# A change to a kernel

A Trainium2 kernel in raw Bass. Each change is traced through the code before it is run; then its result is given, and at the end why.

## The inputs

From the reference program:

~~~python
kernel_name = 'mk_xattn_ffn_d4_seqx_r4_7d67ff'
~~~

The reference program's inputs, by name, type and shape:

~~~text
x: float32 [8, 256, 256]
ctx_1024: float32 [8, 256, 256]
mask_BxS2_bk0: bool [8, 256]
L0_xattn_rms_scale: float32 [256]
L0_xattn_q_w: float32 [4, 256, 64]
L0_xattn_kv_w: float32 [2, 1, 256, 64]
L0_xattn_out_w: float32 [4, 64, 256]
L0_ffn_Wg: float32 [256, 8]
L0_ffn_W1: float32 [8, 256, 512]
L0_ffn_b1: float32 [8, 512]
L0_ffn_W2: float32 [8, 512, 256]
L0_ffn_b2: float32 [8, 256]
L1_xattn_Wq: float32 [256, 256]
L1_xattn_bq: float32 [256]
L1_xattn_Wk: float32 [256, 256]
L1_xattn_bk: float32 [256]
L1_xattn_Wv: float32 [256, 256]
L1_xattn_bv: float32 [256]
L1_xattn_Wo: float32 [256, 256]
L1_xattn_bo: float32 [256]
L1_ffn_gate_W: float32 [256, 8]
L1_ffn_gate_b: float32 [8]
L1_ffn_W1: float32 [8, 256, 512]
L1_ffn_b1: float32 [8, 512]
L1_ffn_W2: float32 [8, 512, 256]
L1_ffn_b2: float32 [8, 256]
L1_ffn_ln_gamma: float32 [256]
L1_ffn_ln_beta: float32 [256]
L2_xattn_ig_kernel: float32 [768, 4]
L2_xattn_ig_bias: float32 [4]
L2_xattn_fg_kernel: float32 [768, 4]
L2_xattn_fg_bias: float32 [4]
L2_xattn_outnorm_weight: float32 [4, 64]
L2_ffn_W_r: float32 [256, 256]
L2_ffn_W_k: float32 [256, 256]
L2_ffn_W_v: float32 [256, 256]
L2_ffn_mu_r: float32 [256]
L2_ffn_mu_k: float32 [256]
L3_xattn_Wq: float32 [256, 256]
L3_xattn_bq: float32 [256]
L3_xattn_Wk: float32 [256, 256]
L3_xattn_bk: float32 [256]
L3_xattn_Wv: float32 [256, 256]
L3_xattn_bv: float32 [256]
L3_xattn_Wo: float32 [256, 256]
L3_xattn_bo: float32 [256]
L3_ffn_router_w: float32 [8, 256]
L3_ffn_router_b: float32 [8]
L3_ffn_W: float32 [8, 256, 512]
L3_ffn_V: float32 [8, 256, 512]
L3_ffn_W_out: float32 [8, 512, 256]
~~~

## The kernel

This version passes the check below. Parts that the changes do not touch are left out, as marked.

~~~python
from contextlib import ExitStack
import numpy as np
import concourse.bass as bass
from concourse import mybir
F32 = mybir.dt.float32
BF16 = mybir.dt.bfloat16
I32 = mybir.dt.int32
U32 = mybir.dt.uint32
U8 = mybir.dt.uint8
ALU = mybir.AluOpType
ACT = mybir.ActivationFunctionType
AX = mybir.AxisListType
P = 128
B, S, D = 8, 256, 256
TPB = S // P
# ... lines 16 to 18 left out
E, H = 8, 512
HC = H // P
R = 128
TILES = 2 * B * S // R + E
CAPACITY = 512
CONST = {}
# ... lines 25 to 27 left out
    CONST[_name] = (_at, _at + _width)
    _at += _width
CONSTS = _at
PRIMED = 1
MINUS_ONES = float(np.array([0xBF80BF80], np.uint32).view(np.float32)[0])
def prime(eng, *sems):
    for sem in sems:
        eng.sem_inc(sem, PRIMED)
# ... lines 36 to 41 left out
    def sem(n):
        made.append(nc.alloc_semaphore(name + n))
        return made[-1]
    return sem
class Chain:
    def __init__(self, eng, sem, base=0):
        self.eng, self.sem, self.base, self.n = eng, sem, base, 0
    def __call__(self, ins):
        self.n += 1
        ins.then_inc(self.sem, 1)
        self.eng.wait_ge(self.sem, self.base + self.n)
def bcast(ap, n):
    return ap.unsqueeze(2).to_broadcast([ap.shape[0], ap.shape[1], n])
def layer_norm_stats(vector, X, stats, moments, var_eps, stats_done, ready, eps=LN_EPS):
# ... lines 56 to 84 left out
def after(eng, sem, count):
    if count > 0:
        eng.wait_ge(sem, count)
def mha_block(nc, G, layer, ctx_t, rt):
    HEADS, DH = 16, D // 16
# ... lines 90 to 93 left out
    X, PS, name = G.X, G.PS, layer + "_"
    w, vec, w_landed = G.weights["w_" + layer], G.weights["v_" + layer], G.landed[layer]
    with ExitStack() as ctx:
        sb = lambda n, shape, dt=F32: ctx.enter_context(nc.sbuf_tensor(name + n, shape, dt))
        sem = semaphores(nc, ctx, name)
# ... lines 99 to 128 left out
        block = ctx.enter_context(nc.Block())
# ... lines 130 to 132 left out
        def _(sync):
            for b in range(B):
                after(sync, v_done, b - 1)
                sync.dma_start(ctxT[:, b % 2, :, :], ctx_t[b].rearrange("(c p) n -> p c n", p=P)).then_inc(ctx_landed[b % 2], 16)
        @block.gpsimd
        def _(pool):
            layer_norm_root(pool, G, rstd, var_eps, var_ready, rstd_ready)
            pool.wait_ge(rstd_ready, 1)
            pool.wait_ge(w_landed, 16 * 2)
            for b in range(B + 3):
                if b < B:
                    after(pool, xT_done, b)
                    for i in range(TPB):
                        t = TPB * b + i
                        ins = pool.tensor_scalar(xn[:, i, :], X[:, t, :], moments[:, t, 0:1], rstd[:, t:t + 1],
                                                 ALU.subtract, ALU.mult)
                    ins.then_inc(xn_ready, 1)
                    pool.wait_ge(xn_ready, b + 1)
                    x = X[:, TPB * b:TPB * (b + 1), :]
                    pool.tensor_tensor(x, x, bo.unsqueeze(1).to_broadcast([P, TPB, D]), ALU.add).then_inc(bo_added, 1)
                if b >= 4:
                    rt.root(pool, b - 4)
                    rt.normalize(pool, b - 4)
                if b >= 5:
                    rt.scatter(pool, b - 5)
        @block.scalar
        def _(act):
# ... lines 160 to 221 left out
        def _(vector):
            if G.moments_made:
                vector.sem_inc(var_ready, 1)
# ... lines 225 to 240 left out
            def maximum(n):
                g = n // 4
                _, p, row = place(n % HEADS)
# ... lines 244 to 294 left out
        def _(pe):
# ... lines 296 to 325 left out
            def project_v(b):
                to = ps_q if b else ps_o
# ... lines 328 to 462 left out
REGION = CAP_TILES * R
SPARE = E * REGION
TOKENS = B * S
ROW = D + 8
TOK, TO, SHARE = D, D + 1, D + 2
LATER = 2 * ROW
class Dispatch:
    def __init__(self, nc, G, ctx, name, layer, joint, capacity=None):
        sb = lambda n, shape, dt=F32: ctx.enter_context(nc.sbuf_tensor(name + n, shape, dt))
        sem = semaphores(nc, ctx, name)
        self.G, self.joint, self.capacity = G, joint, capacity
# ... lines 474 to 482 left out
        self.expert = sb("expert", [P, NT, 2])
# ... lines 484 to 490 left out
        self.tiles, self.tiles_i = sb("tiles", [P, self.W, E]), sb("tiles_i", [P, self.W, E], I32)
        self.first = sb("first", [P, self.W, E])
        self.bounds = sb("bounds", [P, self.W, 3, E], I32)
# ... lines 494 to 501 left out
        self.padded = [[sem(f"padded{n}{e}_") for e in range(E)] for n in range(self.W)]
# ... lines 503 to 528 left out
    def normalize(self, eng, b):
        eng.wait_ge(self.rstd_ready, b + 1)
# ... lines 531 to 534 left out
    def turn(self, pe, b):
        to = self.turned_in[b % len(self.turned_in)]
# ... lines 537 to 551 left out
        at, n = {"rank": (0, TPB * self.W * E), "total": (64, self.W * E)}[part]
        return self.counts_in[:, at:at + n]
    def route(self, pe, b):
        to = self.small(b, "logits")
# ... lines 556 to 562 left out
    def choose(self, vector, b):
# ... lines 564 to 579 left out
        self.chain(vector, vector.tensor_copy(self.expert[:, pair, :], self.best_at[:, pair, 0:2]))
        self.chain(vector, vector.tensor_tensor(self.chosen[:, q, :, 0:2, :],
                                                self.G.const("iota").unsqueeze(1).unsqueeze(1).to_broadcast([P, TPB, 2, E]),
                                                self.expert[:, pair, :].unsqueeze(3).to_broadcast([P, TPB, 2, E]), ALU.is_equal))
# ... lines 584 to 589 left out
    def count(self, pe, b):
        which = slice(2, 3) if self.joint else slice(0, 2)
        of = lambda t: self.chosen[:, b % 2, t, which, :].rearrange("p k e -> p (k e)")
        n = self.W * E
        rank, total = self.small(b, "rank"), self.small(b, "total")
        before, ones = self.G.const("before"), self.G.const("ones")
        pe.wait_ge(self.chosen_ready, b + 1)
        after(pe, self.placed, b)
        pe.matmul(rank[:, 0:n], before, of(0), start=True, stop=True)
        pe.matmul(rank[:, n:2 * n], before, of(1), start=True, stop=False)
        pe.matmul(rank[:, n:2 * n], ones, of(0), start=False, stop=True)
        pe.matmul(total, ones, of(0), start=True, stop=False)
        pe.matmul(total, ones, of(1), start=False, stop=True).then_inc(self.counted, 1)
    def place(self, vector, b):
# ... lines 604 to 617 left out
        if self.joint:
            vector.tensor_copy(self.src[:, pair, TO:TO + 1], self.expert[:, pair, 0:1])
        else:
            second = self.slot[:, pair, 1:2]
            vector.tensor_scalar(self.src[:, pair, TO:TO + 1], second, 2.0, 1.0, ALU.mult, ALU.add)
# ... lines 623 to 628 left out
    def scatter(self, pool, b):
        pool.wait_ge(self.placed, b + 1)
        for t in (TPB * b, TPB * b + 1):
            for k in range(2):
                rows = self.G.rows[0 if self.joint or k == 0 else 1]
                pool.indirect_dma_start(rows[:, :], bass.IndirectOffsetOnAxis(self.slots[:, t, k:k + 1], 0),
# ... lines 635 to 638 left out
    def rows(self, n):
        rows = self.G.rows[n]
        return rows.rearrange("(n k) d -> n (k d)", k=2) if n else rows
    def bound(self, vector):
        chain = lambda ins: self.chain(vector, ins)
        region = self.G.const("region").unsqueeze(1).to_broadcast([P, self.W, E])
        tiles, first = self.tiles[:, :, :], self.first[:, :, :]
        vector.wait_ge(self.counts_read, B)
        vector.tensor_copy(self.bounds[:, :, 2, :], self.running[:, :, :]).then_inc(self.ends_ready, 1)
        chain(vector.tensor_tensor(tiles, self.running[:, :, :], region, ALU.subtract))
        if self.capacity:
            chain(vector.tensor_scalar(tiles, tiles, float(self.capacity), None, ALU.min))
        chain(vector.tensor_scalar(tiles, tiles, float(R - 1), 1.0 / R, ALU.add, ALU.mult))
        chain(vector.tensor_scalar(self.tiles_i[:, :, :], tiles, -0.498, None, ALU.add))
        chain(vector.tensor_scalar(tiles, self.tiles_i[:, :, :], 1.0, None, ALU.max))
        for k in range(self.W):
            ins = vector.tensor_tensor_scan(self.first[:, k, :], self.G.const("ones")[:, 0:E], self.tiles[:, k, :], 0.0,
                                            ALU.mult, ALU.add)
        chain(ins)
        vector.tensor_copy(self.bounds[:, :, 0, :], first)
        chain(vector.tensor_tensor(first, first, tiles, ALU.subtract))
        chain(vector.scalar_tensor_tensor(out=tiles, in0=region, scalar=1.0 / R, in1=first, op0=ALU.mult, op1=ALU.subtract))
        vector.tensor_copy(self.bounds[:, :, 1, :], tiles).then_inc(self.bounds_ready, 1)
# ... lines 662 to 677 stand in the diff
    WB = 3
    HALVES = ((0, 1), (2, 3))
    X, PS = G.X, G.PS
    with ExitStack() as ctx:
        sb = lambda m, shape, dt=F32: ctx.enter_context(nc.sbuf_tensor(name + m, shape, dt))
        sem = semaphores(nc, ctx, name)
        routed = rt.routed
        rt.in_banks([PS[0], PS[1]], [PS[2], PS[3]], PS[4])
        up = [[sb(f"up{q}{i}", [P, DC, H]) for i in range(UP)] for q in range(WB)]
        down = [sb(f"down{q}", [P, HC, D]) for q in range(WB)]
# ... lines 688 to 695 stand in the diff
        share, kept = sb("share", [P, 2, NT]), sb("kept", [P, NT, 2])
        took = sb("took", [P, NT, 2, D])
        gamma_beta = sb("gamma_beta", [P, 2, D])
# ... lines 699 to 702 left out
        shifted, weight_ready, share_s = sem("shifted"), sem("weight_ready"), sem("shares")
        took_landed = [sem(f"took{t}_landed") for t in range(NT)]
        added, stats_done = [sem("first_added"), sem("both_added")], sem("stats_done")
        z_ready, z_root, scaled, gained, out_stored = sem("z_ready"), sem("z_root"), sem("scaled"), sem("gained"), sem("out_stored")
        shifted_x = sem("shifted_x")
# ... lines 708 to 715 stand in the diff
        def each_expert(ends, body):
            for e in range(E):
                body(e, ends[e - 1] if e else 0, ends[e])
            return ends[-1]
# ... lines 720 to 725 stand in the diff
            pool.tensor_tensor(took[:, pair, 1, :], took[:, pair, 1, :],
                               gamma_beta[:, 0, :].unsqueeze(1).to_broadcast([P, TPB, D]), ALU.mult).then_inc(gained, 1)
# ... lines 728 to 777 left out
        @block.sync
        def _(sync):
            if biases is not None:
                sync.dma_start(b1[:, :, :].rearrange("p e c -> p (e c)"), biases[0]).then_inc(biases_landed, 16)
                sync.dma_start(b2[:, :, :].rearrange("p e d -> p (e d)"), biases[1]).then_inc(biases_landed, 16)
            if BOOST:
                sync.dma_start(gamma_beta[:, :, :].rearrange("p i d -> p (i d)"), affine).then_inc(affine_landed, 16)
            sync.wait_ge(rt.ends_ready, 1)
            rt.pad(sync, 0, pads[0], (0,))
            sync.wait_ge(rt.bounds_ready, 1)
            for p, at in enumerate(passes):
                prime(sync, at.x_landed)
# ... lines 790 to 797 stand in the diff
                    sync.wait_ge(rt.padded[p][e], 16)
                    rows = rows_of(sync, p, e) if e else first
                    with sync.Fori(lo, hi) as j:
                        sync.wait_ge(at.xT_ready, PRIMED + j)
                        sync.dma_start(xt[:, 0:width[p]], rows(j)).then_inc(at.x_landed, 16)
# ... lines 803 to 809 stand in the diff
                    continue
                sync.dma_start(took[:, t, :, :].rearrange("p k d -> p (k d)"),
                               G.yout[2 * P * t:2 * P * (t + 1), :].rearrange("(p k) d -> p (k d)", k=2)).then_inc(took_landed[t], 16)
# ... lines 813 to 818 left out
            sync.wait_ge(passes[-1].x_landed, PRIMED + 16 * count + 16)
            sync.sem_inc(went_on, 1)
# ... lines 821 to 827 stand in the diff
                rt.scatter(pool, B - 1)
            else:
# ... lines 830 to 832 left out
                    if step >= 3:
                        rt.scatter(pool, step - 3)
# ... lines 835 to 864 stand in the diff
                    pool.wait_ge(z_ready, b + 1)
                    pool.tensor_tensor(z_rstd[:, pair], z_var[:, pair], G.mhalf(TPB), ALU.pow).then_inc(z_root, 1)
# ... lines 867 to 869 left out
        @block.scalar
        def _(act):
# ... lines 872 to 878 left out
            for b in range(routed, B):
                rt.turned(act, b)
                if BOOST:
                    rt.weigh(act, b)
            act.wait_ge(rt.ends_ready, 1)
            rt.pad(act, 0, pads[0], range(1, 5))
            if not BOOST:
# ... lines 886 to 890 left out
            for p, at in enumerate(passes):
                prime(act, at.gate_ready)
                if not GLU:
                    prime(act, at.hT_ready[0])
                ends = ends_of(act, p)
                def expert(e, lo, hi):
                    n = E * p + e
                    if n + WB - 1 < E * len(passes):
                        if e:
                            act.wait_ge(at.y_done, PRIMED + lo)
                        elif p:
                            act.wait_ge(passes[0].y_done, PRIMED + count)
                        load(n + WB - 1)
                    with act.Fori(lo, hi) as j:
# ... lines 905 to 909 left out
                        else:
                            for m in HALVES[0]:
                                ins = act.activation(hT[:, m, :], ps_h[0][:, m * R:(m + 1) * R], ACT.Relu,
                                                     bias=b1[:, e, m:m + 1])
                            ins.then_inc(at.hT_ready[0], 1)
# ... lines 915 to 928 stand in the diff
                    if 1 <= step <= B:
                        rt.normalize(vector, step - 1)
                    if 2 <= step <= B + 1:
                        rt.choose(vector, step - 2)
                    if step >= 3:
                        rt.place(vector, step - 3)
# ... lines 935 to 941 stand in the diff
                                     ALU.subtract).then_inc(shifted, 1)
            if capacity:
                shares(vector.scalar_tensor_tensor(out=kept[:, :, :], in0=rt.expert[:, :, :], scalar=-float(REGION),
                                                   in1=rt.slot[:, :, :], op0=ALU.mult, op1=ALU.add))
                shares(vector.tensor_scalar(kept[:, :, :], kept[:, :, :], float(capacity), None, ALU.is_lt))
            def share_out():
                vector.wait_ge(weight_ready, 1)
                shares(vector.tensor_reduce(total[:, :], weight[:, :, :] if over_all else weight[:, :, 0:2], AX.X, ALU.add))
                shares(vector.reciprocal(total[:, :], total[:, :]))
                for k in range(2):
                    ins = vector.tensor_tensor(share[:, k, :], weight[:, :, k], total[:, :], ALU.mult)
                shares(ins)
                if capacity:
                    for k in range(2):
                        ins = vector.tensor_tensor(share[:, k, :], share[:, k, :], kept[:, :, k], ALU.mult)
                    shares(ins)
            if not GLU:
                vector.wait_ge(biases_landed, 32)
            for p, at in enumerate(passes):
                prime(vector, at.xT_ready, at.hT_ready[1], at.y_ready, at.gated, at.marked, at.based, at.summed)
                if GLU:
                    prime(vector, at.hT_ready[0])
                ends = ends_of(vector, p)
# ... lines 965 to 968 left out
                def marked(j):
                    vector.wait_ge(at.x_landed, PRIMED + 16 * j + 16)
                    vector.tensor_copy(marks[:, bass.ds(j, 1), :].rearrange("p o k -> p (o k)"), xt[:, TOK:TOK + 4]).then_inc(at.marked, 1)
                    if p:
                        based(j)
                def based(j):
                    if not isinstance(j, int):
                        vector.wait_ge(at.y_ready, PRIMED + j - 1)
                    vector.scalar_tensor_tensor(out=base[:, bass.ds(j % 2, 1), :].rearrange("p o d -> p (o d)"),
                                                in0=xt[:, ROW:ROW + D], scalar=xt[:, SHARE:SHARE + 1], in1=xt[:, 0:D],
                                                op0=ALU.mult, op1=ALU.add).then_inc(at.based, 1)
                marked(0)
                xT_of(0)
                if not BOOST:
                    share_out()
                def expert(e, lo, hi):
                    with vector.Fori(lo, hi) as j:
                        if GLU:
                            flat = lambda a: a[:, :, :].rearrange("p c r -> p (c r)")
                            vector.wait_ge(at.gate_ready, PRIMED + j + 1)
                            vector.wait_ge(at.y_done, PRIMED + j)
# ... lines 990 to 992 left out
                            for i, (m, _) in enumerate(HALVES):
                                part = flat(hT)[:, m * R:(m + 2) * R]
                                vector.tensor_tensor(part, ps_h[0][:, m * R:(m + 2) * R], part, ALU.mult).then_inc(at.hT_ready[i], 1)
                        else:
                            if p:
                                marked(j + 1)
                            vector.wait_ge(at.h_done, PRIMED + 2 * j + 2)
                            for m in HALVES[1]:
                                ins = vector.tensor_scalar(hT[:, m, :], ps_h[1][:, (m - 2) * R:(m - 1) * R],
                                                           b1[:, e, m:m + 1], 0.0, ALU.add, ALU.max)
                            ins.then_inc(at.hT_ready[1], 1)
# ... lines 1004 to 1030 stand in the diff
                combine(vector)
        @block.tensor
        def _(pe):
            pe.wait_ge(rt.w_landed, 32)
            if routed:
                rt.count(pe, B - 2)
                rt.turn(pe, B - 1)
                rt.route(pe, B - 1)
                rt.count(pe, B - 1)
            for step in () if routed else range(1, B + 4):
# ... lines 1041 to 1044 left out
                if 3 <= step <= B + 2:
                    rt.count(pe, step - 3)
            pe.wait_ge(rt.bounds_ready, 1)
            for p, at in enumerate(passes):
                prime(pe, at.xT_done, at.h_done, at.y_done)
                ends = ends_of(pe, p)
                def transposes(j):
                    pe.wait_ge(at.x_landed, PRIMED + 16 * j + 16)
                    pe.wait_ge(at.xT_ready, PRIMED + j)
                    for c in range(DC):
                        to = ps_t[:, c * R:(c + 1) * R]
                        if p:
                            pe.matmul(to, xt[:, c * P:(c + 1) * P], G.const("ident"), start=True, stop=False)
                            ins = pe.matmul(to, xt[:, ROW + c * P:ROW + (c + 1) * P], half[:, :], start=False, stop=True)
                        else:
                            ins = pe.transpose(to, xt[:, c * P:(c + 1) * P], G.const("ident"))
                    ins.then_inc(at.xT_done, 1)
                transposes(0)
                def expert(e, lo, hi):
# ... lines 1064 to 1066 left out
                    with pe.Fori(lo, hi) as j:
                        pe.wait_ge(at.xT_ready, PRIMED + j + 1)
                        for i in reversed(range(UP)):
                            for m in range(HC):
                                into = ps_h[i][:, m * R:(m + 1) * R] if GLU else ps_h[m // 2][:, m % 2 * R:(m % 2 + 1) * R]
# ... lines 1072 to 1077 left out
                        pe.wait_ge(at.y_ready, PRIMED + j)
                        for i, half in enumerate(HALVES):
                            pe.wait_ge(at.hT_ready[i], PRIMED + j + 1)
                            for m in half:
                                ins = pe.matmul(ps_y[:, 0:D], hT[:, m, :], down[q][:, m, :], start=m == 0, stop=m == HC - 1)
                        ins.then_inc(at.y_done, 1)
                each_expert(ends, expert)
def l0_ffn(nc, G, a):
    with ExitStack() as ctx:
        rt = Dispatch(nc, G, ctx, "r0_", "route0", True)
# ... lines 1088 to 1091 left out
    rt.routed = B - 1
def l1(nc, G, a):
    with ExitStack() as ctx:
        rt = Dispatch(nc, G, ctx, "r1_", "route1", False)
# ... lines 1096 to 1099 left out
        rt = Dispatch(nc, G, ctx, "r3_", "route3", True, CAPACITY)
# ... lines 1101 to 1105 left out
def l0_attention(nc, G, a):
    HEADS, DH = 4, 64
# ... lines 1108 to 1111 left out
    X, PS, name = G.X, G.PS, "a0_"
    with ExitStack() as ctx:
        sb = lambda n, shape, dt=F32: ctx.enter_context(nc.sbuf_tensor(name + n, shape, dt))
        sem = semaphores(nc, ctx, name)
# ... lines 1116 to 1146 left out
        block = ctx.enter_context(nc.Block())
        @block.gpsimd
        def _(pool):
            step = Chain(pool, root_s)
            half = G.mhalf(NT)
            pool.wait_ge(var_ready, 1)
            step(pool.tensor_tensor(rstd[:, :], var_eps[:, :], half, ALU.pow))
            step(pool.tensor_tensor(xf[:, :], rstd[:, :], rstd[:, :], ALU.mult))
            step(pool.tensor_tensor(xf[:, :], xf[:, :], moments[:, :, 1], ALU.mult))
            step(pool.tensor_scalar(xf[:, :], xf[:, :], RMS_EPS, None, ALU.add))
            step(pool.tensor_tensor(xf[:, :], xf[:, :], half, ALU.pow))
            pool.tensor_tensor(xf[:, :], xf[:, :], rstd[:, :], ALU.mult).then_inc(root_ready, 1)
            pool.wait_ge(c_sq_ready, 1)
            pool.tensor_tensor(cf[:, :], c_sq[:, :], half, ALU.pow).then_inc(root_ready, 1)
        @block.scalar
        def _(act):
            prime(act, xnT_ready, v_ready, prob_ready)
            def x_turned(b, q):
                act.wait_ge(xT_done, PRIMED + b + 1)
                act.wait_ge(v_done, PRIMED + b)
                act.copy(xnT[:, :, :].rearrange("p c s -> p (c s)"), ps_x[:, :])
                act.copy(cnT[:, :, :].rearrange("p c s -> p (c s)"), ps_q[:, :]).then_inc(xnT_ready, 1)
            def values(b, q):
                act.wait_ge(v_done, PRIMED + b + 1)
                if not isinstance(b, int) or b >= 2:
                    act.wait_ge(pv_done, PRIMED + GB * (b - 1))
                act.copy(vaug[:, q, :, 0:DH], ps_q[:, 0:TPB * DH].rearrange("p (k v) -> p k v", v=DH)).then_inc(v_ready, 1)
            def exponents(b, q, g, before):
                if isinstance(b, int) and b == B:
                    return
                act.wait_ge(max_ready, PRIMED + GB * b + g + 1)
                if before is not None or g >= 2:
                    act.wait_ge(probT_done, PRIMED + GB * b + g - 1)
                for i in range(2):
                    ins = act.activation(prob[:, g % 2, i, :], masked[:, g % 2, i, :], ACT.Exp,
                                         bias=nmax[:, g % 2, i:i + 1], scale=-1.0)
                ins.then_inc(prob_ready, 1)
            act.wait_ge(G.mask_landed, 16)
            act.copy(kept[:, :, :], G.mask[:, :, :]).then_inc(kept_ready, 1)
            act.wait_ge(ones_ready, 1)
            over_batches(act, {1: x_turned, 3: values}, exponents, GB, {})
        @block.vector
        def _(vector):
# ... lines 1190 to 1254 left out
            def pair(b, q, g, before):
                if not isinstance(b, int) or b < B:
# ... lines 1257 to 1260 left out
                    vector.tensor_tensor(m, ps_s[:, :].rearrange("p (h s) -> p h s", s=S),
                                         floor[:, bass.ds(b, 1), :].to_broadcast([P, 2, S]), ALU.max).then_inc(masked_ready, 1)
# ... lines 1263 to 1281 left out
        def _(pe):
# ... lines 1283 to 1377 left out
def l2_attention(nc, G, a):
    HEADS, DH = 4, 64
# ... lines 1380 to 1383 left out
    X, PS, name = G.X, G.PS, "a2_"
    BIG = 3.0e38
    with ExitStack() as ctx:
        sb = lambda n, shape, dt=F32: ctx.enter_context(nc.sbuf_tensor(name + n, shape, dt))
        sem = semaphores(nc, ctx, name)
# ... lines 1389 to 1419 left out
        block = ctx.enter_context(nc.Block())
        @block.sync
        def _(sync):
            sync.dma_start(ctxT[:, :, :, :].rearrange("p b c s -> p (b c) s"),
                           a["ctxT"].rearrange("b (c p) s -> p (b c) s", p=P)).then_inc(ctx_landed, 16)
        @block.gpsimd
        def _(pool):
# ... lines 1427 to 1468 left out
        def _(act):
            prime(act, decay_ready, square_ready)
            act.wait_ge(abs_ready, 1)
            act.activation(soft[:, :, :], soft[:, :, :], ACT.Exp, scale=-1.0).then_inc(act_s, 1)
            act.wait_ge(act_s, 1)
            act.activation(soft[:, :, :], soft[:, :, :], ACT.Ln, bias=1.0).then_inc(soft_ready, 1)
            act.wait_ge(cols_done, 1)
            rows_of = lambda i: ps_c[:, i * NT * HEADS:(i + 1) * NT * HEADS]
            act.activation(cols[:, 1, :, :].rearrange("p t n -> p (t n)"), rows_of(1), ACT.Exp, scale=-1.0)
            act.mul(cols[:, 0, :, :].rearrange("p t n -> p (t n)"), rows_of(0), -1.0).then_inc(cols_ready, 1)
            def exponents(b, q, n, before):
                if isinstance(b, int) and b == B:
                    return
                act.wait_ge(expo_ready, PRIMED + HEADS * b + n + 1)
                if before is not None or n >= 2:
                    act.wait_ge(cT_ready, PRIMED + HEADS * b + n - 1)
                act.activation(decay[:, n % 2, :], expo[:, n % 2, :], ACT.Exp).then_inc(decay_ready, 1)
            def squares(b, q):
                act.wait_ge(h_ready, PRIMED + b + 1)
                act.activation(square[:, :, :], h[:, :, :], ACT.Square).then_inc(square_ready, 1)
            over_batches(act, {}, exponents, HEADS, {1: squares})
        @block.vector
        def _(vector):
# ... lines 1492 to 1502 left out
            def x_turned(b):
                vector.wait_ge(xT_done, PRIMED + b + 1)
                vector.tensor_copy(xnT[:, bass.ds(b, 1), :, :].rearrange("p o c s -> p (o c s)"), ps_x[:, :]).then_inc(xnT_ready, 1)
# ... lines 1506 to 1581 left out
            def variance(b, q):
# ... lines 1583 to 1586 left out
                vector.sem_inc(chain_s, 1)
# ... lines 1588 to 1592 left out
        def _(pe):
# ... lines 1594 to 1675 left out
def l2_ffn(nc, G, a):
    X, PS, name = G.X, G.PS, "f2_"
    with ExitStack() as ctx:
        sb = lambda n, shape, dt=F32: ctx.enter_context(nc.sbuf_tensor(name + n, shape, dt))
        sem = semaphores(nc, ctx, name)
# ... lines 1681 to 1696 left out
        block = ctx.enter_context(nc.Block())
        @block.sync
        def _(sync):
            for i in range(3):
                sync.dma_start(w[:, i, :, :], a["w_mix"][i].rearrange("(c p) n -> p c n", p=P)).then_inc(landed, 16)
            sync.dma_start(mu[:, :, :].rearrange("p i c -> p (i c)"), a["mu_mix"]).then_inc(landed, 16)
        @block.gpsimd
        def _(pool):
            layer_norm_root(pool, G, rstd, var_eps, var_ready, rstd_ready)
        @block.scalar
        def _(act):
            prime(act, xnT_ready, relu_s, act_ready, recep_ready)
            act.wait_ge(zero_ready, 1)
            def x_turned(b, q):
                act.wait_ge(xT_done, PRIMED + b + 1)
                act.wait_ge(mixed_ready, PRIMED + 2 * b)
                act.copy(xnT[:, q, :, 1:S + 1], PS[q][:, :].rearrange("p (c s) -> p c s", s=S)).then_inc(xnT_ready, 1)
            def body(b, q, more):
                act.wait_ge(k_done, PRIMED + b + 1)
                act.wait_ge(v_done, PRIMED + b)
                k = act_k[:, q, :, :].rearrange("p c s -> p (c s)")
                act.activation(k, PS[2 + q][:, :], ACT.Relu).then_inc(relu_s, 1)
                act.wait_ge(relu_s, PRIMED + b + 1)
                act.activation(k, k, ACT.Square).then_inc(act_ready, 1)
                if more:
                    x_turned(b + 1, 1 - q)
                act.wait_ge(r_done, PRIMED + b + 1)
                act.activation(recep[:, q, :, :].rearrange("p k d -> p (k d)"), PS[4 + q][:, :],
                               ACT.Sigmoid).then_inc(recep_ready, 1)
            x_turned(0, 0)
            one_ahead(act, body)
        @block.vector
        def _(vector):
            prime(vector, step_s, out_s, added, xn_ready, mixed_ready)
            vector.memset(xnT[:, :, :, 0:1], 0.0).then_inc(zero_ready, 1)
            layer_norm_stats(vector, X, stats, moments, var_eps, stats_done, var_ready)
            vector.wait_ge(landed, 16 * 4)
            vector.wait_ge(rstd_ready, 1)
            def mix(b, q):
                vector.wait_ge(xT_done, PRIMED + b)
                for k in range(TPB):
                    ins = vector.tensor_scalar(xn[:, q, k, :], X[:, TPB * b + k, :], moments[:, TPB * b + k, 0:1],
                                               rstd[:, bass.ds(TPB * b + k, 1)], ALU.subtract, ALU.mult)
                ins.then_inc(xn_ready, 1)
                vector.wait_ge(xnT_ready, PRIMED + b + 1)
                before, now = xnT[:, q, :, 0:S], xnT[:, q, :, 1:S + 1]
                vector.tensor_tensor(step_x[:, :, :], now, before, ALU.subtract).then_inc(step_s, 1)
                vector.wait_ge(step_s, PRIMED + b + 1)
                if not isinstance(b, int) or b >= 2:
                    vector.wait_ge(r_done, PRIMED + b - 1)
                for i in (1, 0):
                    for c in range(DC):
                        ins = vector.scalar_tensor_tensor(out=mixed[:, q, i, c, :], in0=step_x[:, c, :],
                                                          scalar=mu[:, i, c:c + 1], in1=before[:, c, :],
                                                          op0=ALU.mult, op1=ALU.add)
                    ins.then_inc(mixed_ready, 1)
            def body(b, q, more):
                if more:
                    mix(b + 1, 1 - q)
                vector.wait_ge(recep_ready, PRIMED + b + 1)
                vector.wait_ge(v_done, PRIMED + b + 1)
                vector.wait_ge(added, PRIMED + b)
                vector.tensor_tensor(out[:, :, :], PS[6 + q][:, :].rearrange("p (k d) -> p k d", d=D),
                                     recep[:, q, :, :], ALU.mult).then_inc(out_s, 1)
                vector.wait_ge(out_s, PRIMED + b + 1)
                x = X[:, bass.ds(TPB * b, TPB), :]
                vector.tensor_tensor(x, x, out[:, :, :], ALU.add).then_inc(added, 1)
            mix(0, 0)
            one_ahead(vector, body)
        @block.tensor
        def _(pe):
            prime(pe, xT_done, k_done, r_done, v_done)
# ... lines 1769 to 1805 left out
class Shared:
    def __init__(self, X, consts, PS):
        self.X, self.consts, self.PS = X, consts, PS
    def const(self, name):
        lo, hi = CONST[name]
        return self.consts[:, lo:hi]
# ... lines 1812 to 1820 left out
def build(nc, a, out):
    x_rows = a["x"].rearrange("b (k p) d -> p (b k) d", p=P)
    out_rows = out.rearrange("b (k p) d -> p (b k) d", p=P)
    with ExitStack() as ctx:
        X = ctx.enter_context(nc.sbuf_tensor("X", [P, NT, D], F32))
        consts = ctx.enter_context(nc.sbuf_tensor("consts", [P, CONSTS], F32))
        PS = [ctx.enter_context(nc.psum_tensor(f"bank{i}", [P, 512], F32)) for i in range(8)]
        x_landed = ctx.enter_context(nc.semaphore("x_landed"))
        stored = ctx.enter_context(nc.semaphore("stored"))
        G = Shared(X, consts, PS)
        G.moments_made = False
        G.stats = ctx.enter_context(nc.sbuf_tensor("x_stats", [P, NT, 6], F32))
        G.moments = ctx.enter_context(nc.sbuf_tensor("x_moments", [P, NT, 2], F32))
        G.var_eps = ctx.enter_context(nc.sbuf_tensor("x_var_eps", [P, NT], F32))
        G.mask = ctx.enter_context(nc.sbuf_tensor("mask", [P, B, S], U8))
        G.mask_landed = ctx.enter_context(nc.semaphore("mask_landed"))
        G.context = ctx.enter_context(nc.sbuf_tensor("context", [P, NT, D], F32))
        G.context_landed = ctx.enter_context(nc.semaphore("context_landed"))
        G.weights, G.landed = {}, {}
        for layer, parts in KEPT.items():
            G.landed[layer] = ctx.enter_context(nc.semaphore(f"weights_{layer}_landed"))
# ... lines 1842 to 1862 stand in the diff
                    if len(shape) == 3:
                        to, source = to[:, :, :, :].rearrange("p i c n -> p (i c) n"), source.rearrange("i (c p) n -> p (i c) n", p=P)
                    elif len(shape) == 2:
                        to, source = to[:, :, :], source.rearrange("(c p) n -> p c n", p=P)
                    else:
                        to = to[:, :]
                    eng.dma_start(to, source).then_inc(G.landed[layer], 16)
            @block.scalar
            def _(act):
                act.dma_start(G.context[:, :, :], a["ctx"].rearrange("b (k p) d -> p (b k) d", p=P)).then_inc(G.context_landed, 16)
                act.dma_start(G.mask[:, :, :].rearrange("p b s -> p (b s)"), a["kept"].to_broadcast([P, B * S])).then_inc(G.mask_landed, 16)
            @block.sync
            def _(sync):
                sync.dma_start(X[:, :, :], x_rows).then_inc(x_landed, 16)
                sync.dma_start(consts[:, :], a["consts"]).then_inc(x_landed, 16)
                for layer in KEPT:
                    keep(sync, layer)
                sync.wait_ge(x_landed, 32)
        for layer in LAYERS:
            layer(nc, G, a)
        with nc.Block() as block:
            @block.sync
            def _(sync):
                if not G.out_written:
                    sync.dma_start(out_rows, X[:, :, :]).then_inc(stored, 16)
                    sync.wait_ge(stored, 16)
                sync.wait_ge(G.context_landed, 16)
                sync.wait_ge(G.mask_landed, 16)
                for layer, parts in KEPT.items():
                    sync.wait_ge(G.landed[layer], 16 * len(parts))
# ... lines 1893 to 1900 left out
def constants():
    c = np.zeros((P, CONSTS), np.float32)
    def put(name, value):
        lo, hi = CONST[name]
        c[:, lo:hi] = value
# ... lines 1906 to 1912 left out
    put("pads", np.concatenate([2 * TOKENS + p, np.full((P, 1), -1), 2 * (SPARE + p) + 1], axis=1))
# ... lines 1914 to 1928 left out
    for q, at in (("q", S), ("k", 0)):
        angle = np.arange(at, at + S, dtype=np.float32)[None, :] / scale[row % (HEAD // 2)][:, None]
        by = np.float32(-(HEAD ** -0.5) if q == "q" else 1.0)
# ... lines 1932 to 1934 left out
def kernel(**inputs):
# ... lines 1936 to 1939 left out
    rows = lambda a: np.broadcast_to(a.reshape(1, -1), (P, a.size))
    chunks = lambda a: T(a.reshape(-1, P))
    cat = lambda *a: np.ascontiguousarray(np.concatenate(a, axis=1))
    laid = {"x": i["x"], "consts": constants(), "ctx": i["ctx_1024"],
# ... lines 1944 to 1950 left out
    for n in "13":
        part = lambda m: by_feature(i[f"L{n}_xattn_{m}"]) if m[1] in "qk" else i[f"L{n}_xattn_{m}"]
        laid["w_mha" + n] = np.stack([T(part("W" + m)) for m in "qkvo"])
        laid["v_mha" + n] = cat(apart(part("bq"), 0), apart(part("bk"), -1), rows(part("bv")), rows(part("bo")))
# ... lines 1955 to 1988 left out
~~~

## The check

Each version is built for the chip and then run in the instruction-level simulator with its race detector on. The run must end, and the outputs must be finite and agree with the reference within bounds. A version can fail by a data race, a semaphore race, a deadlock, NaN or inf, wrong values, a read of memory that it has not written, or a refusal by the build. The simulator fills memory that was never written with NaN and refuses most reads of bytes that still belong to an earlier tile. The race detector takes semaphore waits and drains, with what follows from them, as order. Queue order serves between TensorE's matmuls and transposes, except in the row-tile case below; on another engine it does not order a compute instruction's write after an earlier compute instruction's read, whatever the distance. It also counts as data races, when nothing orders them, two engines on one PSUM bank and 32-partition quadrant, reads included; two matmuls from different row tiles of one tiling mode into one bank and quadrant; and two Pool instructions in which different Q7 cores both read or both write the same 16 partitions, the cores being counted from each operand's start partition. A wait on an engine's compute instruction covers its earlier compute instructions. Most reads of SBUF or PSUM bytes last written under another tensor's name are refused, padding included.

## Change 1, to the kernel above

~~~diff
--- before.py
+++ after.py
@@ -662,16 +662,16 @@
     def pad(self, eng, n, pads, experts):
         for e in experts:
             at = eng.value_load(self.bounds[0:1, n, 2, e:e + 1], min_val=0, max_val=SPARE - R)
-            eng.dma_start(self.rows(n)[bass.ds(at, R), :], pads[:, :]).then_inc(self.padded[n][e], 16)
+            eng.dma_start(self.rows(n)[bass.ds(at, R), :], pads[e % 2][:, :]).then_inc(self.padded[n][e], 16)
 class Pass:
     def __init__(self, sem, p):
         s = lambda n: sem(f"{n}{p}_")
         self.x_landed, self.xT_done, self.xT_ready = s("x_landed"), s("xT_done"), s("xT_ready")
         self.h_done, self.hT_ready = s("h_done"), [s("hT0_ready"), s("hT1_ready")]
         self.gate_ready, self.gated = s("gate_ready"), s("gated")
-        self.y_done, self.y_ready, self.stored = s("y_done"), s("y_ready"), s("stored")
+        self.y_done, self.y_ready, self.stored = s("y_done"), s("y_ready"), [s("stored0"), s("stored1")]
         self.based, self.summed = s("based"), s("summed")
-        self.marked, self.taken = s("marked"), s("taken")
+        self.marked = s("marked")
 def moe_block(nc, G, name, rt, weights, biases, capacity=None, over_all=True, affine=None, out_rows=None):
     GLU, BOOST = biases is None, affine is not None
     UP = len(weights) - 1
@@ -688,8 +688,7 @@
         b1, b2 = sb("b1", [P, E, HC]), sb("b2", [P, E, D])
         xt, xT = sb("xt", [P, LATER if BOOST else ROW]), sb("xT", [P, DC, R])
         hT, gate = sb("hT", [P, HC, R]), sb("gate", [P, HC, R])
-        y, z, sent = sb("y", [P, ROW]), sb("z", [P, D]), sb("sent", [P, ROW])
-        sent_to = sb("sent_to", [P, 1], U32)
+        y, z, y2 = sb("y", [P, 2, ROW]), sb("z", [P, 2, D]), sb("y2", [P, D])
         half, base = sb("half", [P, P]), sb("base", [P, 2, D])
         marks, to = sb("marks", [P, TILES + 1, 4]), sb("to", [P, 2], U32)
         weight, total = sb("weight", [P, NT, 8]), sb("total", [P, NT])
@@ -708,8 +707,9 @@
         went_on = sem("went_on")
         ps_t, ps_y, ps_h = PS[4], PS[5], [PS[6], PS[7]]
         passes = [Pass(sem, p) for p in range(2 if BOOST else 1)]
-        pads = [G.pads[1], G.pads[0]] if BOOST else [G.pads[0][:, 0:ROW]]
         width = [ROW, LATER]
+        pads = [[sb(f"pad{p}{k}", [P, width[p]]) for k in range(2)] for p in range(len(passes))]
+        zeroed = sem("zeroed")
         block = ctx.enter_context(nc.Block())
         def ends_of(eng, p):
             return [eng.value_load(rt.bounds[0:1, p, 0, e:e + 1], min_val=0, max_val=TILES) for e in range(E)]
@@ -720,6 +720,11 @@
         def rows_of(eng, p, e):
             start = eng.value_load(rt.bounds[0:1, p, 1, e:e + 1], min_val=0, max_val=E * CAP_TILES)
             return lambda j: rt.rows(p)[bass.ds(((j + start).with_bounds(min_val=0, max_val=E * CAP_TILES - 1)) * R, R), :]
+        def all_stored(eng, at, count):
+            pairs = (count + 1) >> 1
+            for k in range(2):
+                eng.wait_ge(at.stored[k], 16 * (k + 1) + 16 * pairs)
+                eng.sem_inc(went_on, 1)
         def gain(pool, b):
             pair = slice(TPB * b, TPB * (b + 1))
             pool.wait_ge(scaled, b + 1)
@@ -790,8 +795,7 @@
                 first = rows_of(sync, p, 0)
                 ends = ends_of(sync, p)
                 if p:
-                    sync.wait_ge(passes[0].stored, 16 + 16 * count)
-                    sync.sem_inc(went_on, 1)
+                    all_stored(sync, passes[0], count)
                 else:
                     sync.wait_ge(rt.scattered, rt.all_scattered)
                 def tiles(e, lo, hi):
@@ -803,7 +807,7 @@
                 count = each_expert(ends, tiles)
                 sync.wait_ge(at.xT_ready, PRIMED + count)
                 sync.dma_start(xt[:, 0:width[p]], rt.rows(p)[0:R, :]).then_inc(at.x_landed, 16)
-                sync.wait_ge(at.stored, 16 + 16 * count)
+                all_stored(sync, at, count)
             for t in range(NT):
                 if BOOST:
                     sync.dma_start(took[:, t, 0, :], G.yout[P * t:P * (t + 1), :]).then_inc(took_landed[t], 16)
@@ -821,7 +825,9 @@
         @block.gpsimd
         def _(pool):
             for p, at in enumerate(passes):
-                pool.dma_start(G.yout[2 * TOKENS + p * R:2 * TOKENS + (p + 1) * R, :], pads[0][:, 0:D]).then_inc(at.stored, 16)
+                for i, k in enumerate((0, 1, 1)):
+                    at_row = 2 * TOKENS + (3 + 3 * p + i) * R
+                    pool.dma_start(G.yout[at_row:at_row + R, :], X[:, 0, :]).then_inc(at.stored[k], 16)
             if routed:
                 rt.root(pool, B - 1)
                 rt.scatter(pool, B - 2)
@@ -835,30 +841,26 @@
             pool.wait_ge(rt.ends_ready, 1)
             rt.pad(pool, 0, pads[0], range(5, E))
             pool.wait_ge(rt.bounds_ready, 1)
+            if BOOST:
+                rt.pad(pool, 1, pads[1], range(E))
             for p, at in enumerate(passes):
-                prime(pool, at.taken)
+                away, width = (G.rows[1], ROW) if BOOST and p == 0 else (G.yout, D)
+                count = pool.value_load(rt.bounds[0:1, p, 0, E - 1:E], min_val=1, max_val=TILES)
                 if p:
                     pool.wait_ge(affine_landed, 16)
-                def tiles(e, lo, hi):
-                    if BOOST and p == 0:
-                        rt.pad(pool, 1, pads[1], (e,))
-                    if p:
-                        x = X[:, TPB * e:TPB * (e + 1), :]
+                    for b in range(B):
+                        x = X[:, TPB * b:TPB * (b + 1), :]
                         pool.tensor_tensor(x, x, gamma_beta[:, 1, :].unsqueeze(1).to_broadcast([P, TPB, D]),
                                            ALU.add).then_inc(shifted_x, 1)
-                    away, width = (G.rows[1], ROW) if BOOST and p == 0 else (G.yout, D)
-                    with pool.Fori(lo, hi) as j:
-                        pool.wait_ge(at.stored, 16 + 16 * j)
+                with pool.Fori(0, (count + 1) >> 1) as j:
+                    for k in range(2):
+                        pool.wait_ge(at.y_ready, PRIMED + 2 * j + k + 1)
                         pool.sem_inc(went_on, 1)
-                        pool.wait_ge(at.y_ready, PRIMED + j + 1)
-                        pool.sem_inc(went_on, 1)
-                        pool.tensor_copy(sent_to[:, 0:1], to[:, 0:1])
-                        pool.tensor_copy(sent[:, 0:width], (z if p else y)[:, 0:width]).then_inc(at.taken, 1)
-                        pool.wait_ge(at.taken, PRIMED + j + 1)
-                        pool.sem_inc(went_on, 1)
-                        pool.indirect_dma_start(away[:, :], bass.IndirectOffsetOnAxis(sent_to[:, 0:1], 0),
-                                                sent[:, 0:width], None).then_inc(at.stored, 16)
-                each_expert(ends_of(pool, p), tiles)
+                        if k:
+                            pool.wait_ge(at.stored[1], 32 + 16 * j)
+                            pool.sem_inc(went_on, 1)
+                        pool.indirect_dma_start(away[:, :], bass.IndirectOffsetOnAxis(to[:, k:k + 1], 0),
+                                                (z if p else y)[:, k, 0:width], None).then_inc(at.stored[k], 16)
             if BOOST:
                 for b in range(B):
                     pair = slice(TPB * b, TPB * (b + 1))
@@ -915,14 +917,31 @@
                 count = each_expert(ends, expert)
         @block.vector
         def _(vector):
+            def lay_pads():
+                lo, _ = CONST["pads"]
+                trash, none, beside = (G.consts[:, lo + k:lo + k + 1] for k in range(3))
+                tiles = [pad for of in pads for pad in of]
+                for pad in tiles:
+                    ins = vector.memset(pad[:, :], 0.0)
+                ins.then_inc(zeroed, 1)
+                vector.wait_ge(zeroed, 1)
+                for p in range(len(passes)):
+                    for k in range(2):
+                        vector.tensor_scalar(pads[p][k][:, TOK:TOK + 1], trash, float(R * k), None, ALU.add)
+                        if BOOST and p == 0:
+                            vector.tensor_scalar(pads[p][k][:, TO:TO + 1], beside, float(2 * R * k), None, ALU.add)
+                        else:
+                            vector.tensor_copy(pads[p][k][:, TO:TO + 1], none)
             if routed:
                 rt.moments_of(vector, B - 1)
                 rt.place(vector, B - 2)
                 rt.normalize(vector, B - 1)
+                lay_pads()
                 rt.choose(vector, B - 1)
                 rt.place(vector, B - 1)
             else:
                 rt.begin(vector)
+                lay_pads()
                 for step in range(B + 3):
                     if step < B:
                         rt.moments_of(vector, step)
@@ -935,7 +954,7 @@
             rt.bound(vector)
             shares = Chain(vector, share_s)
             if BOOST:
-                shares(vector.memset(y[:, D:ROW], 0.0))
+                shares(vector.memset(y[:, :, D:ROW], 0.0))
                 shares(vector.tensor_scalar(half[:, :], G.const("ident"), 0.5, None, ALU.mult))
             if not BOOST:
                 vector.tensor_tensor(weight[:, :, :], rt.best[:, :, :], rt.best[:, :, 0:1].to_broadcast([P, NT, 8]),
@@ -1004,27 +1023,30 @@
                         if not p:
                             marked(j + 1)
                         xT_of(j + 1)
+                        out_to = lambda a: a[:, bass.ds(j % 2, 1), 0:D].rearrange("p o d -> p (o d)")
                         mark = lambda k: marks[:, bass.ds(j, 1), k]
                         vector.wait_ge(at.marked, PRIMED + j + 1)
-                        vector.wait_ge(at.taken, PRIMED + j)
+                        vector.wait_ge(at.stored[0], 16 + 16 * (j >> 1))
+                        vector.wait_ge(at.stored[1], 16 + 16 * ((j + 1) >> 1))
                         if not BOOST:
-                            vector.scalar_tensor_tensor(out=to[:, 0:1], in0=mark(1), scalar=float(e), in1=mark(0),
+                            vector.scalar_tensor_tensor(out=to[:, bass.ds(j % 2, 1)], in0=mark(1), scalar=float(e), in1=mark(0),
                                                         op0=ALU.not_equal, op1=ALU.add)
                         else:
-                            vector.tensor_copy(to[:, 0:1], mark(0 if p else 1))
+                            vector.tensor_copy(to[:, bass.ds(j % 2, 1)], mark(0 if p else 1))
                         vector.wait_ge(at.y_done, PRIMED + j + 1)
                         if GLU:
-                            vector.tensor_copy(y[:, 0:D], ps_y[:, 0:D]).then_inc(at.y_ready, 1)
+                            vector.tensor_copy(out_to(y), ps_y[:, 0:D]).then_inc(at.y_ready, 1)
                         elif p:
-                            vector.tensor_tensor(y[:, 0:D], ps_y[:, 0:D], b2[:, e, :], ALU.add).then_inc(at.summed, 1)
+                            vector.tensor_tensor(y2[:, :], ps_y[:, 0:D], b2[:, e, :], ALU.add).then_inc(at.summed, 1)
                             vector.wait_ge(at.summed, PRIMED + j + 1)
                             vector.wait_ge(at.based, PRIMED + j + 1)
-                            vector.scalar_tensor_tensor(out=z[:, :], in0=y[:, 0:D], scalar=mark(3),
+                            vector.scalar_tensor_tensor(out=out_to(z), in0=y2[:, :], scalar=mark(3),
                                                         in1=base[:, bass.ds(j % 2, 1), :].rearrange("p o d -> p (o d)"),
                                                         op0=ALU.mult, op1=ALU.add).then_inc(at.y_ready, 1)
                         else:
-                            vector.tensor_tensor(y[:, 0:D], ps_y[:, 0:D], b2[:, e, :], ALU.add).then_inc(at.y_ready, 1)
+                            vector.tensor_tensor(out_to(y), ps_y[:, 0:D], b2[:, e, :], ALU.add).then_inc(at.y_ready, 1)
                 each_expert(ends, expert)
+                vector.sem_inc(at.y_ready, 1)
             if BOOST:
                 fuse(vector)
             else:
@@ -1842,21 +1864,9 @@
             for n, shape in parts:
                 G.weights[n] = ctx.enter_context(nc.sbuf_tensor("kept_" + n, [P] + shape, F32))
         G.out_rows, G.out_written = out_rows, False
-        G.rows = [nc.dram_tensor(f"rows{i}", ((i + 1) * (SPARE + R), ROW), F32, kind="Internal").ap() for i in range(2)]
-        G.yout = nc.dram_tensor("yout", (2 * TOKENS + 2 * R, D), F32, kind="Internal").ap()
-        G.pads = [ctx.enter_context(nc.sbuf_tensor(f"pad{i}", [P, (LATER, ROW)[i]], F32)) for i in range(2)]
-        zeroed = ctx.enter_context(nc.semaphore("zeroed"))
+        G.rows = [nc.dram_tensor(f"rows{i}", ((i + 1) * (SPARE + 2 * R), ROW), F32, kind="Internal").ap() for i in range(2)]
+        G.yout = nc.dram_tensor("yout", (2 * TOKENS + 9 * R, D), F32, kind="Internal").ap()
         with nc.Block() as block:
-            @block.vector
-            def _(vector):
-                vector.memset(G.pads[0][:, :], 0.0)
-                vector.memset(G.pads[1][:, :], 0.0).then_inc(zeroed, 1)
-                vector.wait_ge(zeroed, 1)
-                vector.wait_ge(x_landed, 32)
-                lo, _ = CONST["pads"]
-                vector.tensor_copy(G.pads[0][:, TOK:TOK + 2], consts[:, lo:lo + 2])
-                vector.tensor_copy(G.pads[1][:, TOK:TOK + 1], consts[:, lo:lo + 1])
-                vector.tensor_copy(G.pads[1][:, TO:TO + 1], consts[:, lo + 2:lo + 3])
             def keep(eng, layer):
                 for n, shape in KEPT[layer]:
                     to, source = G.weights[n], a[n]
~~~

### Trace

1. The hunks, in order.
 - `pad` takes `pads[e % 2]`. `stored` becomes two semaphores and `taken` goes.
 - `y` and `z` get two slots, `y2` is new, `sent` and `sent_to` go.
 - Per-block `pads` tiles and `zeroed` replace the global pads.
 - `all_stored` is new, and sync uses it twice.
 - Pool primes `stored` with three DMAs per pass from `X[:, 0, :]`. Its tile loop runs over pairs and scatters `y`/`z` directly.
 - Vector gains `lay_pads`, slot indices `j % 2`, waits on both `stored`, and a final `sem_inc(at.y_ready, 1)`.
 - `rows` grows to `SPARE + 2 * R` and `yout` to `2 * TOKENS + 9 * R`.

2. DRAM extents. The primes use `2 * TOKENS + (3 + 3 * p + i) * R`. The largest index is 3 + 3 + 2 = 8, which ends at 9R and fits. Trash tokens are 2·TOKENS + p + R·k, plus 1 from `not_equal` without BOOST, so the offset is at most 127 + 128 + 1 = 256. That lies in the third R block, below the primes at 3R. For `TO` in BOOST pass 0, 2(SPARE + 127) + 1 + 256 = 2·SPARE + 511, and `rows1` has 2·SPARE + 512 rows. All are inside.

3. Do two scatters in flight share trash rows? Tiles j and j+1 can overlap. Pad rows stand in an expert's last tile, so two neighbouring tiles that both hold pads belong to experts e and e+1, whose parities differ. With the +1, k = 0 covers offsets 1..128 and k = 1 covers 129..256. These are disjoint. Tile j+2 reuses slot j%2 only after its `stored` wait.

4. Are the pads written before they are read? `memset` covers every tile, `zeroed` is waited at 1, then the TOK and TO columns are written. `rt.bound` later increments `ends_ready` on a vector instruction, and each caller of `rt.pad` waits for it. The wait covers the earlier vector instructions. The widths agree: ROW for `rows(0)`, LATER for `rows(1)`.

5. Slot waits on vector. At j=0 they are stored[0] ≥ 16 and stored[1] ≥ 16. At j=1, stored[0] ≥ 16 and stored[1] ≥ 32. At j=2, stored[0] ≥ 32 and stored[1] ≥ 32. At j=3, stored[0] ≥ 32 and stored[1] ≥ 48. The primes leave 16 and 32. Slot 0 at j=2 needs tile 0: 16 + 16 = 32, right. Slot 1 at j=3 needs tile 1: 32 + 16 = 48, right. At j=8 the wait stored[0] ≥ 80 means four scatters, tiles 0, 2, 4 and 6. The slots are protected, and no cycle arises, because pool issues tile j on y_ready ≥ PRIMED + j + 1.

6. The tail. `bound` takes the maximum with 1 per expert, so count is at least 8. With count 9, pairs is 5. In the last trip k=1 waits y_ready ≥ PRIMED + 10, which vector's extra increment supplies, and stored[1] ≥ 32 + 64 = 96, which is tiles 1, 3, 5 and 7. It resends tile 7 to the same rows, after tile 7's own scatter completed. Slot 1 and `to[:, 1]` were written long before. `all_stored` expects 16 + 80 and 32 + 80, and pool issues five of each, so the counts close.

7. `to` serves both passes. Pass 1 writes it after `marked`, which follows `x_landed`; sync loads that after `all_stored(sync, passes[0], count)`. Ordered.

8. How many increments can meet the first wait on `stored[1]`? `for i, k in enumerate((0, 1, 1))` issues two DMAs that each add 16 to `stored[1]`, with no wait between them. Vector's trip j=0 executes `vector.wait_ge(at.stored[1], 16 + 16 * ((j + 1) >> 1))`, which is 16. If both DMAs are still in flight then, the first alone, the second alone, or part of each can bring the value to 16. The Trainium skill, page "DMA: Bandwidth & Descriptors", says that two in-flight DMAs sharing a semaphore can pass a wait early through mixed engine completions, and asks for one semaphore per slot in flight. The wait guards no bytes of its own at j=0, so the data come out right. It would then still be a wait that different increments can meet. Pool's full wait at 32 comes later, and no wait on `stored[1]` before vector's j=0 asks for both. The finding stays open.

9. Vector's extra increment: `each_expert(ends, expert)` and then `vector.sem_inc(at.y_ready, 1)`. The last tile's copy carries `.then_inc(at.y_ready, 1)`, and no wait or drain stands between the two. The Trainium skill's page "PSUM — Partial Sum Buffer" says that a semaphore increment on a sequencer instruction can fire while the engine instruction before it is still running. With count 9, pool's wait at PRIMED + 9 could then be met by tile 7's increment plus the bare one, before tile 8 is in `y`. That is the same class again, with a data hazard behind it. How `sem_inc` lowers is not printed.

10. X as source of the primes. Pass 1's three DMAs also read `X[:, 0, :]` at block start, on `passes[1].stored`. Pool's `pool.tensor_tensor(x, x, gamma_beta...)` at b=0 writes those bytes after waiting `affine_landed` and pass-0 semaphores. No wait on `passes[1].stored` precedes it. Pool's waits on later scatters of its own queue bear on the reads only through ring order. Unless ring order covers those reads, a data race is possible here, in the BOOST layer, which comes after the first MoE block. Without BOOST, `combine` writes X at the end, after vector's waits for both primes.

11. Operands. `y[:, k, 0:width]` and `to[:, k:k + 1]` are plain SBUF slices. The vector outputs are SBUF with one PSUM input. Net growth in BOOST is about 5 KB per partition; the total cannot be formed.

12. Weighing. Values, extents and wait counts agree, so wrong values and deadlock are unlikely. The fault met first would be the wait at 16 on `stored[1]` with two primes unordered, in the first MoE block; the bare `y_ready` increment is of the same class. The X write in BOOST ranks after these. If the checker takes increments issued from one queue as ordered, all three would close and the version would pass. The forecast is a semaphore race, with a pass as the main alternative.

Verdict before the run: it fails with a semaphore race (chance of passing: 39 in 100).

### Result

The version failed with a semaphore race.

~~~text
SemaphoreRace: Pool (I-1875) waits for semaphore $179 f0_y_ready0_ >= 36, which can be met by DVE (I-3243) (incremented it to 36) and also by DVE (I-3252) (incremented it to 37): on hardware the wait may pass after either.
~~~

## Trying a fix

Step 9 found it: Pool's 36 is `PRIMED` + 35, tile 34. I-3243 is likely that tile's write, I-3252 the bare `sem_inc` reaching 37. The increment needs a completion wait before it. Steps 8 and 10 name unwaited primes; each gets a wait.

~~~diff
--- before.py
+++ after.py
@@ -829,4 +829,5 @@
                     at_row = 2 * TOKENS + (3 + 3 * p + i) * R
                     pool.dma_start(G.yout[at_row:at_row + R, :], X[:, 0, :]).then_inc(at.stored[k], 16)
+                    pool.wait_ge(at.stored[k], 16 * max(i, 1))
             if routed:
                 rt.root(pool, B - 1)
@@ -1047,4 +1048,5 @@
                             vector.tensor_tensor(out_to(y), ps_y[:, 0:D], b2[:, e, :], ALU.add).then_inc(at.y_ready, 1)
                 each_expert(ends, expert)
+                vector.wait_ge(at.y_ready, PRIMED + ends[-1])
                 vector.sem_inc(at.y_ready, 1)
             if BOOST:
~~~

Vector's bare increment now follows all counted tile increments, so Pool's last odd-count wait cannot be met early. Waits at 16, 16 and 32 order the two `stored[1]` primes and finish every read of `X` before Pool changes it. Each wait needs only work already issued, so no cycle arises, and totals stay unchanged. The main risk is a fault in the BOOST layer or in the direct scatters that the first message hid. Chance of passing: 72 in 100.

The patched version passed the check.

The pass confirms the wait before the bare increment; the patched version was not run on a chip. The prime waits were not tested alone and go further: Pool gives up all overlap between its primes. The forecast's "Pool's last odd-count wait cannot be met early" names the wrong wait. The one at risk is the last tile's, whether the count is odd or even; at an odd count Pool's last wait, one higher, is meant for the bare increment.

## Why change 1 failed

The deciding rule: an increment that could meet a wait in place of one that the wait counts must be ordered before or after that wait, or after the increments that the wait counted. The bare increment was ordered after neither. Before the change, increments of `y_ready` after the prime came from vector's tile writes, and vector's wait on `taken` put each next one after Pool's wait for the tile before. After the change the tile writes are still ordered among themselves: vector waits for `y_done` of tile j, and PE gives it only after `pe.wait_ge(at.y_ready, PRIMED + j)`, which counts tile j-1's increment. Nothing of the kind stood before the bare increment. A chip could be harmed by scattering stale rows (not run).

The trace in hindsight. Step 9 decided it: it named the bare increment, the missing wait and the right arithmetic, but was ranked below another cause.

Step 12 foresaw the kind of failure but is false in "the fault met first would be the wait at 16 on `stored[1]`": the message names `y_ready`. Its condition for a pass, "If the checker takes increments issued from one queue as ordered", did not hold: both reported increments are DVE's.

The patched version also puts waits behind the primes of steps 8 and 10. Step 9's doubt about how `sem_inc` lowers is settled only for the checker, which counts it as unordered.

To carry over. When a bare `sem_inc` is added after instructions that increment the same semaphore on completion, check that a wait or a drain puts it after the last of those increments, or that it is ordered after the consumer's wait for the last item; otherwise that wait can be met by the bare one.
